# A change to a kernel

A Trainium2 kernel in raw Bass. Each change is traced through the code before it is run; then its result is given, and at the end why.

## The inputs

From the reference program:

~~~python
kernel_name = 'mk_flamingo_gated_d1_seqx_r4_c52ec3'
~~~

The reference program's inputs, by name, type and shape:

~~~text
x: float32 [32, 128, 256]
ctx_1024: float32 [32, 128, 256]
g_xattn: float32 [1]
g_ffn: float32 [1]
L0_xattn_wq_w: float32 [256, 256]
L0_xattn_wq_b: float32 [256]
L0_xattn_wk_w: float32 [256, 256]
L0_xattn_wk_b: float32 [256]
L0_xattn_wv_w: float32 [256, 256]
L0_xattn_wv_b: float32 [256]
L0_xattn_fo_w: float32 [256, 256]
L0_xattn_fo_b: float32 [256]
L0_ffn_weight: float32 [256, 256]
~~~

## The kernel

This version passes the check below. Parts that the changes do not touch are left out, as marked.

~~~python
from contextlib import ExitStack
import concourse.bass as bass
from concourse import mybir
F32 = mybir.dt.float32
F32R = mybir.dt.float32r
ALU = mybir.AluOpType
ACT = mybir.ActivationFunctionType
AX_X = mybir.AxisListType.X
P = 128
HEADS = 16
GROUP = 4
MASKED = -1e30
LN_EPS = 1e-5
TERNARY_EPS = 1e-5
LAG = dict(ln1=0, turn=1, project=5, score=13, value=14, out=20, x1t=21, ffn=22)
CHUNKS = ((0, 1), (2, 3), (4,), (5,))
FIRST = LAG["score"]
AHEAD = 2
C_AHEAD = 2
SLOTS = 26
FREE = 16
SHARED = (*range(14, 23), 24, 26, 28)
SLOW = 26
def gated_block(nc, x, ctx, g_xattn, g_ffn, wq, bq, wk, bk, wv, bv, wo, bo, wf, out, q_dram, k_dram, v_dram,
                attn_dram):
    B, L, D = x.shape
    HD = D // HEADS
    KC = D // P
    NT = B
    NG = NT // GROUP
    N = GROUP * L
    SQ = 4
    R = N // 8
    HV = HD + 1
    assert L == P and D == KC * P and HD == 16 and HEADS == 16 and NT % GROUP == 0 and R == 64
    STEPS = NT + LAG["ffn"] + 1
    OPENED = FIRST - LAG["turn"]
    with ExitStack() as es:
        def sb(name, shape, dt=F32):
            return es.enter_context(nc.sbuf_tensor(name, shape, dt))
        def ps(name):
            return es.enter_context(nc.psum_tensor(name, [P, 512], F32))
        def sem(name):
            return es.enter_context(nc.semaphore(name))
        def sems(name, n):
            return [sem(f"{name}{i}") for i in range(n)]
        x_all = sb("x_all", [P, SLOTS, D])
        c_in = sb("c_in", [P, 4, D])
        xn = sb("xn", [P, 4, D])
        xc_t = sb("xc_t", [P, 2, 2, 2 * KC, N], F32R)
        x1_t = sb("x1_t", [P, 2, 2, KC * L], F32R)
        nat = sb("nat", [P, 6, N])
        q_z = sb("q_z", [P, 2, 2, HEADS, R])
        k_z = sb("k_z", [P, 2, GROUP, HEADS, R])
        v_z = sb("v_z", [P, 2, GROUP, HV, R])
        shifted = sb("shifted", [P, 2, 256])
        probs_t = sb("probs_t", [P, 2, 16, 2, HEADS])
        row_max = sb("row_max", [P, 16])
        recip = sb("recip", [P, 16])
        attn = sb("attn", [P, 256])
        attn_t = sb("attn_t", [P, 2, HEADS, R])
        attn_in = sb("attn_in", [P, 2, KC, N])
        stats1 = sb("stats1", [P, 8, 6])
        mv1 = sb("mv1", [P, 8, 2])
        var1 = sb("var1", [P, 8])
        rstd1 = sb("rstd1", [P, 8])
        mr1 = sb("mr1", [P, 8])
        base1 = sb("base1", [P, 8])
        stats2 = sb("stats2", [P, 2, 6])
        mv2 = sb("mv2", [P, 2, 2])
        var2 = sb("var2", [P, 2])
        rstd2 = sb("rstd2", [P, 2])
        gain2 = sb("gain2", [P, 8])
        neg_half = sb("neg_half", [P, 4])
        ident = sb("ident", [P, P])
        in_class = sb("in_class", [P, 8])
        is_low = sb("is_low", [P, 1])
        half_bias = sb("half_bias", [P, 2])
        wq_t = sb("wq_t", [P, 2, KC, D], F32R)
        wk_t = sb("wk_t", [P, 2, KC, D], F32R)
        wv_t = sb("wv_t", [P, 2, KC, D], F32R)
        wo_t = sb("wo_t", [P, KC * D])
        wf_t = sb("wf_t", [P, KC * D], F32R)
        wt = sb("wt", [P, KC * D])
        bo_gated = sb("bo_gated", [P, D])
        bias_col = sb("bias_col", [P, 3 * KC])
        gates = sb("gates", [P, 2])
        gates_t = sb("gates_t", [P, 2])
        scal = sb("scal", [P, 8])
        p_tr = ps("p_tr")
        p_proj = [ps("p_proj0"), ps("p_proj1")]
        p_score = ps("p_score")
        p_tx = ps("p_tx")
        p_value = ps("p_value")
        p_out = ps("p_out")
        p_ffn = ps("p_ffn")
        p_turn = p_tx[:, 0:256]
        p_abs = p_score[:, 256:257]
        w_loaded = sems("w_loaded", 5)
        bias_loaded = [sem("k_bias_loaded"), sem("v_bias_loaded"), sem("q_bias_loaded")]
        gates_loaded = sem("gates_loaded")
        x_loaded = sems("x_loaded", 8)
        c_loaded = sems("c_loaded", 4)
        y_stored = sems("y_stored", 4)
        nat_written = [sem("k_written"), sem("v_written"), sem("q_written")]
        q_stacked = sems("q_stacked", 2)
        k_stacked = sems("k_stacked", 2)
        v_stacked = sems("v_stacked", 2)
        attn_written = sem("attn_written")
        attn_loaded = sems("attn_loaded", 2)
        q_zeroed = sem("q_zeroed")
        k_zeroed = sems("k_zeroed", 2)
        v_zeroed = sems("v_zeroed", 2)
        v_ones = sems("v_ones", 2)
        const_ready = sem("const_ready")
        ones_ready = sem("ones_ready")
        q_bias_scaled = sem("q_bias_scaled")
        is_low_ready = sem("is_low_ready")
        masks_ready = sem("masks_ready")
        warmed = sem("warmed")
        wo_ordered = sem("wo_ordered")
        w_transposed = sem("w_transposed")
        w_hi = sem("w_hi")
        abs_summed = sem("abs_summed")
        abs_total = sem("abs_total")
        setup_chain = sem("setup_chain")
        w_ready = sem("w_ready")
        wf_ready = sem("wf_ready")
        gates_tanh = sem("gates_tanh")
        bo_ready = sem("bo_ready")
        stats1_done = sem("stats1_done")
        mv1_done = sem("mv1_done")
        var1_done = sem("var1_done")
        rstd1_done = sem("rstd1_done")
        mr1_done = sem("mr1_done")
        base1_done = sem("base1_done")
        stats2_done = sem("stats2_done")
        mv2_done = sem("mv2_done")
        var2_done = sem("var2_done")
        rstd2_done = sem("rstd2_done")
        gain2_done = sem("gain2_done")
        mean_ready = sem("mean_ready")
        wt_ready = sem("wt_ready")
        wt_meant = sem("wt_meant")
        xn_ready = sem("xn_ready")
# ... lines 146 to 150 left out
        projected = sem("projected")
        nat_ready = sem("nat_ready")
        scored = sem("scored")
        max_done = sem("max_done")
        shift_done = sem("shift_done")
        probs_turned = sem("probs_turned")
        exp_done = sem("exp_done")
        value_done = sem("value_done")
        recip_done = sem("recip_done")
        attn_kept = sem("attn_kept")
        attn_turned = sem("attn_turned")
        out_done = sem("out_done")
        x1_ready = sem("x1_ready")
        x1_turned = sem("x1_turned")
        x1_hi = sem("x1_hi")
        x1_lo = sem("x1_lo")
        ffn_done = sem("ffn_done")
        y_ready = sem("y_ready")
        y_scaled = sem("y_scaled")
        y_added = sem("y_added")
        weights = [wk, wv, wq, wo, wf]
        w_raw = [attn_t[:, i // 2, 8 * (i % 2):8 * (i % 2) + 8, :].rearrange("p i r -> p (i r)").rearrange(
            "p (c d) -> p c d", c=KC) for i in range(4)]
        w_raw.append(attn_in[:, 0, 0, :].rearrange("p (c d) -> p c d", c=KC))
        wo_raw = attn_in[:, 0, 1, :].rearrange("p (c d) -> p c d", c=KC)
        w_bank = [p_out, p_ffn, p_value, p_out, p_ffn]
        bo_row = attn
        y_part = xn[:, 0:2, :]
        mean_row = attn_in[:, 1, 0, 0:P]
        ones_f = shifted[:, 0, 0:P]
        q_scale = float(HD) ** -0.5
        KINDS = ((wk_t, 1.0, KC, True), (wv_t, 1.0, KC, False), (wq_t, q_scale, 0, True))
        PAIRS = (("c", 0), ("c", 2), ("c", 4), ("x", 0), ("x", 2), ("c", 6), ("x", 4), ("x", 6))
        PLACES = ((0, 0), (0, 1), (0, 2), (0, 3), (0, 4), (0, 5), (1, 0), (1, 1), (1, 2), (1, 3), (1, 4), (1, 5))
        def place(g, c):
            return PLACES.index((g, c)) if g < 2 else 6 * g + c
        def pair_bank(j):
            return (p_tr, p_score, p_tx)[j % 3]
        def tr_bank(t):
            return {8: p_tx, 10: p_value, 11: p_out}.get(t, p_tr)
        def turns(t):
            return 1 + PAIRS.index(("x", t // 2 * 2)) if t < 8 else t + 1
        def c_turns(t):
            return 1 + PAIRS.index(("c", t // 2 * 2)) if t < 8 else t + 1
        def head_minor(w):
            return w.rearrange("p (c i d) -> p c d i", c=KC, i=HEADS)
        def scratch(dram, g):
            if dram is attn_dram:
                return dram[g:g + 1, :, :].rearrange("a p m -> (a p m)")
            n = NT // 2 // NG
            return dram[n * g:n * g + n, :, :, :].rearrange("a m p r -> (a m p r)")
        def chunk_rows(dram, g, c):
            return scratch(dram, g).rearrange("(k c p r) -> c p k r", k=8, c=KC, r=R)[c, :, :, :]
        def class_rows(dram, g, first, n):
            return scratch(dram, g).rearrange("(n f) -> n f", n=P)[first:first + n, :]
        def row(g, u, sq, x, s2):
            return 16 * sq + 8 * x + 4 * s2 + u if g < NG - 1 else 16 * u + 4 * sq + 2 * x + s2
        def x1t_bank(o):
            return p_tx[:, 256:512] if o < FREE else p_proj[0][:, 0:256]
        def wait_y(engine, f):
            if f in SHARED:
                engine.wait_ge(y_added, SHARED.index(f) + 1)
            else:
                engine.wait_ge(y_ready, f + 1 - sum(1 for n in SHARED if n < f))
        def wait_products(engine, f):
            if f in SHARED:
                engine.wait_ge(y_scaled, SHARED.index(f) + 1)
            else:
                wait_y(engine, f)
        def at(s, stage):
            n = s - LAG[stage]
            if stage in ("x1t", "ffn") and n >= SLOW:
                n = n - 1 if n > SLOW else NT
            return n if 0 <= n < NT else None
        def begun(s, stage):
            return max(0, min(NT, s - LAG[stage] + 1))
        block = es.enter_context(nc.Block())
        @block.sync
        def _(sp):
            def load_x(t):
                if t >= 8:
                    sp.wait_ge(xn_ready, t - 7)
                if t >= SLOTS:
                    sp.wait_ge(y_stored[(t - SLOTS) % 4], 16 * ((t - SLOTS) // 4 + 1))
                sp.dma_start(x_all[:, t % SLOTS, :], x[t, :, :]).then_inc(x_loaded[t % 8], 16)
            def load_c(t):
                if t >= 4:
                    sp.wait_ge(xc_turned, c_turns(t - 4))
                sp.dma_start(c_in[:, t % 4, :], ctx[t, :, :]).then_inc(c_loaded[t % 4], 16)
            def load_weight(i):
                sp.dma_start(w_raw[i], weights[i].rearrange("(c p) d -> p c d", p=P)).then_inc(w_loaded[i], 16)
            def load_bias(i):
                for c in range(KC):
                    b = (bk, bv, bq)[i]
                    if KINDS[i][3]:
                        col = b.rearrange("(i c d a) -> c d i a", c=KC, i=HEADS, a=1)[c, :, :, :]
                    else:
                        col = b[c * P:c * P + P].rearrange("(p a) -> p a", a=1)
                    sp.dma_start(bias_col[:, KC * i + c:KC * i + c + 1], col,
                                 allow_slow_non_contiguous=True).then_inc(bias_loaded[i], 16)
            def load_gates():
                sp.dma_start(bo_row[:, :], bo.rearrange("(a d) -> a d", a=1).to_broadcast([P, D])
                             ).then_inc(gates_loaded, 16)
                for i, g in enumerate((g_xattn, g_ffn)):
                    sp.dma_start(gates[:, i:i + 1],
                                 g.rearrange("(a d) -> a d", a=1).to_broadcast([P, 1])).then_inc(gates_loaded, 16)
            def read_q(g):
                sp.wait_ge(nat_written[2], 32 * (g + 1))
                if g >= 2:
                    sp.wait_ge(scored, GROUP * (g - 1))
                else:
                    sp.wait_ge(q_zeroed, g + 1)
                for a in range(2):
                    sp.dma_start(q_z[64 * a:64 * a + 64, g % 2, a, :, :].rearrange("p i r -> p (i r)"),
                                 class_rows(q_dram, g, 64 * a, 64)).then_inc(q_stacked[g % 2], 16)
            def read_k(g):
                sp.wait_ge(nat_written[0], 32 * (g + 1))
                if g >= 2:
                    sp.wait_ge(scored, GROUP * (g - 1))
                else:
                    sp.wait_ge(k_zeroed[g], 2)
                for b in range(GROUP):
                    for a in range(2):
                        h = 64 * a + 16 * b
                        sp.dma_start(k_z[h:h + 16, g % 2, b, :, :].rearrange("p i r -> p (i r)"),
                                     class_rows(k_dram, g, h, 16)).then_inc(k_stacked[g % 2], 16)
            def read_v(g):
                sp.wait_ge(nat_written[1], 32 * (g + 1))
                if g >= 2:
                    sp.wait_ge(value_done, GROUP * (g - 1))
                else:
                    sp.wait_ge(v_zeroed[g], 2)
                for b in range(GROUP):
                    sp.dma_start(v_z[32 * b:32 * b + 32, g % 2, b, 0:HD, :].rearrange("p d r -> p (d r)"),
                                 class_rows(v_dram, g, 32 * b, 32)).then_inc(v_stacked[g % 2], 16)
            def write_attn(g):
                sp.wait_ge(attn_turned, GROUP * (g + 1))
                sp.dma_start(attn_dram[g, :, :], attn_t[:, g % 2, :, :].rearrange("p i r -> p (i r)")
                             ).then_inc(attn_written, 16)
            def read_attn(g):
                sp.wait_ge(attn_written, 16 * (g + 1))
                if g >= 2:
                    sp.wait_ge(out_done, GROUP * (g - 1))
                for c in range(KC):
                    sp.dma_start(attn_in[:, g % 2, c, :].rearrange("p (k r) -> p k r", r=R),
                                 chunk_rows(attn_dram, g, c)).then_inc(attn_loaded[g % 2], 16)
            def last_rows(u):
                return scratch(attn_dram, NG - 1).rearrange("(u f) -> u f", u=GROUP)[u, :]
            def write_last(u):
                g = NG - 1
                sp.wait_ge(attn_turned, GROUP * g + u + 1)
                sp.dma_start(last_rows(u).rearrange("(p f) -> p f", p=P),
                             attn_t[:, g % 2, 4 * u:4 * u + 4, :].rearrange("p i r -> p (i r)")
                             ).then_inc(attn_written, 16)
            def read_last(u):
                g = NG - 1
                sp.wait_ge(attn_written, 16 * (g + u + 1))
                if u == 0:
                    sp.wait_ge(out_done, GROUP * (g - 1))
                for c in range(KC):
                    sp.dma_start(attn_in[:, g % 2, c, u * P:u * P + P].rearrange("p (k r) -> p k r", k=8),
                                 last_rows(u).rearrange("(k c p r) -> c p k r", k=8, c=KC, p=P)[c, :, :, :]
                                 ).then_inc(attn_loaded[g % 2], 16)
            def store(f):
                wait_y(sp, f)
                sp.dma_start(out[f, :, :], x_all[:, f % SLOTS, :]).then_inc(y_stored[f % 4], 16)
            def step(s):
                a = s - LAG["value"]
                if a >= GROUP and a % GROUP == 0 and a // GROUP < NG:
                    read_attn(a // GROUP - 1)
                if NT - GROUP < a <= NT:
                    read_last(a - 1 - (NT - GROUP))
                if AHEAD <= s + AHEAD < NT:
                    load_x(s + AHEAD)
                if AHEAD <= s + C_AHEAD < NT:
                    load_c(s + C_AHEAD)
                f = at(s - 1, "ffn")
                if f is not None:
                    store(f)
                n = s - LAG["project"]
                if s == FIRST + 1:
                    read_k(1)
                if s == FIRST + 2:
                    read_q(1)
                if s == FIRST + 3:
                    read_v(1)
                if n >= 2 * GROUP and n % GROUP == 3 and n // GROUP < NG:
                    read_k(n // GROUP)
                if n == NT:
                    write_attn(a // GROUP)
                if n >= 3 * GROUP and n % GROUP == 0 and n // GROUP <= NG:
                    read_v(n // GROUP - 1)
                    read_q(n // GROUP - 1)
                if 0 <= a < NT - GROUP and a % GROUP == GROUP - 1 and n != NT:
                    write_attn(a // GROUP)
                elif NT - GROUP <= a < NT:
                    write_last(a - (NT - GROUP))
            load_c(1)
            load_weight(0)
            load_c(3)
            load_x(1)
            load_x(3)
            load_weight(1)
            load_weight(2)
            load_bias(0)
            for t in range(4, 8):
                load_x(t)
            load_c(4)
            load_c(5)
            load_bias(1)
            load_bias(2)
            load_c(6)
            load_c(7)
            load_weight(3)
            load_weight(4)
            load_gates()
            for t in range(8, 13):
                load_x(t)
            read_k(0)
            for t in range(8, 12):
                load_c(t)
            read_q(0)
            load_x(13)
            load_c(12)
            load_c(13)
            read_v(0)
            for t in range(14, FIRST + AHEAD):
                load_x(t)
            load_c(14)
            for s in range(FIRST, STEPS + 1):
                step(s)
            for i in range(4):
                sp.wait_ge(y_stored[i], 16 * (NT // 4))
        @block.gpsimd
        def _(pool):
            pool.memset(ident[:, :], 0.0).then_inc(const_ready, 1)
            pool.memset(neg_half[:, :], -0.5).then_inc(const_ready, 1)
            pool.memset(mean_row[:, :], 1.0 / D).then_inc(mean_ready, 1)
            pool.memset(in_class[:, :], 1.0).then_inc(const_ready, 1)
            pool.wait_ge(const_ready, 3)
            pool.affine_select(out=ident[:, :], in_=ident[:, :], compare_op=ALU.not_equal, fill=1.0, base=0,
                               pattern=[[-1, P]], channel_multiplier=1).then_inc(const_ready, 1)
            pool.affine_select(out=in_class[:, :], in_=in_class[:, :], compare_op=ALU.is_ge, fill=0.0, base=0,
                               pattern=[[-16, 8]], channel_multiplier=1).then_inc(const_ready, 1)
            pool.wait_ge(const_ready, 5)
            pool.affine_select(out=in_class[:, :], in_=in_class[:, :], compare_op=ALU.is_ge, fill=0.0, base=15,
                               pattern=[[16, 8]], channel_multiplier=-1).then_inc(const_ready, 1)
            def fill_q(slot):
                pool.memset(q_z[:, slot, :, :, :], 0.0).then_inc(q_zeroed, 1)
            def fill_k(slot, half):
                pool.memset(k_z[:, slot, 2 * half:2 * half + 2, :, :], 0.0).then_inc(k_zeroed[slot], 1)
            def fill_v(slot, half):
                pool.memset(v_z[:, slot, 2 * half:2 * half + 2, :, :], 0.0).then_inc(v_zeroed[slot], 1)
            def order_wo():
                pool.wait_ge(w_loaded[3], 16)
                nc.gpsimd.tensor_copy(wo_raw.rearrange("p c (d i) -> p c d i", i=HEADS),
                                      w_raw[3].rearrange("p c (i d) -> p c d i", i=HEADS)).then_inc(wo_ordered, 1)
            def spreads1(t, n):
                i = t % 8
                pool.wait_ge(mv1_done, t + n)
                nc.gpsimd.tensor_scalar(var1[:, i:i + n], mv1[:, i:i + n, 1], LN_EPS, None, ALU.add
                                        ).then_inc(var1_done, n)
                pool.wait_ge(var1_done, t + n)
                nc.gpsimd.tensor_tensor(rstd1[:, i:i + n], var1[:, i:i + n], neg_half[:, 0:n], ALU.pow
                                        ).then_inc(rstd1_done, n)
                pool.wait_ge(rstd1_done, t + n)
                if n == 1:
                    nc.gpsimd.tensor_scalar(base1[:, i:i + 1], mv1[:, i, 0:1], rstd1[:, i:i + 1], -1.0, ALU.mult,
                                            ALU.mult).then_inc(base1_done, 1)
                else:
                    nc.gpsimd.tensor_tensor(mr1[:, i:i + n], mv1[:, i:i + n, 0], rstd1[:, i:i + n], ALU.mult
                                            ).then_inc(mr1_done, n)
                    pool.wait_ge(mr1_done, t + n)
                    nc.gpsimd.tensor_scalar(base1[:, i:i + n], mr1[:, i:i + n], -1.0, None, ALU.mult
                                            ).then_inc(base1_done, n)
            def normal1(t):
                i = t % 8
                pool.wait_ge(x_loaded[t % 8], 16 * (t // 8 + 1))
                if t >= 4:
                    pool.wait_ge(xc_turned, turns(t - 4))
                pool.wait_ge(base1_done, t + 1)
                nc.gpsimd.tensor_scalar(xn[:, t % 4, :], x_all[:, t % SLOTS, :], rstd1[:, i:i + 1], base1[:, i:i + 1],
                                        ALU.mult, ALU.add).then_inc(xn_ready, 1)
            def gains2(o):
                i = o % 2
                pool.wait_ge(mv2_done, o + 1)
                nc.gpsimd.tensor_scalar(var2[:, i:i + 1], mv2[:, i, 1:2], LN_EPS, None, ALU.add).then_inc(var2_done, 1)
                pool.wait_ge(var2_done, o + 1)
                nc.gpsimd.tensor_tensor(rstd2[:, i:i + 1], var2[:, i:i + 1], neg_half[:, 0:1], ALU.pow
                                        ).then_inc(rstd2_done, 1)
                if o == 0:
                    pool.wait_ge(setup_chain, 4)
                if o >= 8:
                    wait_y(pool, o - 8)
                pool.wait_ge(rstd2_done, o + 1)
                nc.gpsimd.tensor_tensor(gain2[:, o % 8:o % 8 + 1], rstd2[:, i:i + 1], scal[:, 4:5], ALU.mult
                                        ).then_inc(gain2_done, 1)
            def add_y(f):
                i = SHARED.index(f)
                pool.wait_ge(y_scaled, i + 1)
                nc.gpsimd.tensor_tensor(x_all[:, f % SLOTS, :], x_all[:, f % SLOTS, :], y_part[:, i % 2, :], ALU.add
                                        ).then_inc(y_added, 1)
            def add_bias(o):
                if o == 0:
                    pool.wait_ge(bo_ready, 1)
                pool.wait_ge(xn_ready, o + 1)
                nc.gpsimd.tensor_tensor(x_all[:, o % SLOTS, :], x_all[:, o % SLOTS, :], bo_gated[:, :], ALU.add
                                        ).then_inc(bias_added, 1)
            def step(s):
# ... lines 460 to 466 left out
                o = s + 5 - LAG["out"]
                if 0 <= o < NT:
                    add_bias(o)
                o = at(s, "out")
# ... lines 471 to 485 left out
            spreads1(8, 4)
            for t in range(8, 12):
                normal1(t)
            spreads1(12, 1)
            normal1(12)
            fill_k(1, 0)
            fill_k(1, 1)
            for s in range(FIRST, STEPS):
                step(s)
        @block.scalar
        def _(act):
            def load_c(t):
                act.dma_start(c_in[:, t, :], ctx[t, :, :]).then_inc(c_loaded[t], 16)
            def load_x(t):
                act.dma_start(x_all[:, t, :], x[t, :, :]).then_inc(x_loaded[t], 16)
            def weight_hi(i):
                w, scale, _, minor = KINDS[i]
                act.wait_ge(w_transposed, i + 1)
                src = w_bank[i][:, :]
                to = w[:, 0, :, :].rearrange("p c d -> p (c d)")
                if minor:
                    src = head_minor(src)
                    to = to.rearrange("p (c d i) -> p c d i", c=KC, i=HEADS)
                act.activation(to, src, ACT.Copy, scale=scale).then_inc(w_hi, 1)
            def weights_of():
                act.wait_ge(w_transposed, 4)
                act.activation(wo_t[:, :], w_bank[3][:, :], ACT.Copy).then_inc(w_hi, 1)
                act.wait_ge(w_loaded[4], 16)
                act.activation(wt[:, :],
                               w_raw[4].rearrange("p c d -> p (c d)"), ACT.Abs,
                               accum_out=scal[:, 0:1]).then_inc(abs_summed, 1)
            def gates_of():
                act.wait_ge(gates_loaded, 48)
                act.activation(gates_t[:, :], gates[:, :], ACT.Tanh).then_inc(gates_tanh, 1)
                act.wait_ge(gates_tanh, 1)
                act.activation(bo_gated[:, :], bo_row[:, :], ACT.Copy, scale=gates_t[:, 0:1]).then_inc(bo_ready, 1)
            def write_chunk(g, c):
                act.wait_ge(nat_ready, place(g, c) + 1)
                act.dma_start(chunk_rows((k_dram, v_dram, q_dram)[c // KC], g, c % KC),
                              nat[:, c, :].rearrange("p (k r) -> p k r", r=R)).then_inc(nat_written[c // KC], 16)
            def keep_chunk(g, c):
                i = place(g, c)
                act.wait_ge(projected, i + 1)
                if g == 0:
                    if c // KC < 2:
                        act.wait_ge(bias_loaded[c // KC], 16 * KC)
                    else:
                        act.wait_ge(q_bias_scaled, 1)
                if g > 0:
                    act.wait_ge(nat_written[c // KC], 32 * g)
                src, to = p_proj[i % 2][:, :], nat[:, c, :]
                if g < NG - 1:
                    y = 16 if KINDS[c // KC][3] else 8
                else:
                    y = 4 if KINDS[c // KC][3] else 2
                src = src.rearrange("p (w h y) -> p h w y", h=8, y=y)
                to = to.rearrange("p (h w y) -> p h w y", h=8, y=y)
                act.activation(to, src, ACT.Identity, bias=bias_col[:, c:c + 1]).then_inc(nat_ready, 1)
                write_chunk(g, c)
            def pair_hi(j):
                what, t = PAIRS[j]
                b = 0 if what == "x" else KC
                act.wait_ge(xc_turned, j + 1)
                to = xc_t[:, t // GROUP, 0, b:b + KC, t % GROUP * L:t % GROUP * L + 2 * L]
                act.activation(to.rearrange("p k (t l) -> p k t l", t=2),
                               pair_bank(j)[:, :].rearrange("p (t k l) -> p k t l", t=2, k=KC), ACT.Copy
                               ).then_inc(xc_hi, 1)
            def tile_hi(t):
                g, o = t // GROUP, t % GROUP * L
                act.wait_ge(xc_turned, t + 1)
                if g >= 2:
                    act.wait_ge(projected, 6 * (g - 1))
                act.activation(xc_t[:, g % 2, 0, :, o:o + L], tr_bank(t)[:, :].rearrange("p (b l) -> p b l", b=2 * KC),
                               ACT.Copy).then_inc(xc_hi, 1)
            def scale_y(f):
                i = SHARED.index(f)
                act.wait_ge(ffn_done, f + 1)
                act.wait_ge(gain2_done, f + 1)
                if i >= 2:
                    act.wait_ge(y_added, i - 1)
                act.activation(y_part[:, i % 2, :], p_ffn[:, 0:D], ACT.Copy, scale=gain2[:, f % 8:f % 8 + 1]
                               ).then_inc(y_scaled, 1)
            def step(s):
# ... lines 569 to 572 left out
                if o is not None:
                    act.wait_ge(x1_turned, o + 1)
                    if o >= 2:
                        act.wait_ge(ffn_done, o - 1)
                    act.activation(x1_t[:, o % 2, 0, :], x1t_bank(o), ACT.Copy).then_inc(x1_hi, 1)
                t = at(s, "turn")
                if t is not None:
# ... lines 580 to 629 left out
        def _(dve):
            def fill_v(slot, half):
                dve.memset(v_z[:, slot, 2 * half:2 * half + 2, :, :], 0.0).then_inc(v_zeroed[slot], 1)
            def ones_v(slot):
                dve.wait_ge(v_zeroed[slot], 2)
                for b in range(GROUP):
                    dve.memset(v_z[32 * b:32 * b + 32, slot, b, HD, :], 1.0).then_inc(v_ones[slot], 1)
            def weight_lo(i):
                w, scale, _, minor = KINDS[i]
                dve.wait_ge(w_hi, i + 1)
                for kc in range(KC):
                    src = w_bank[i][:, kc * D:kc * D + D]
                    hi, lo = w[:, 0, kc, :], w[:, 1, kc, :]
                    if minor:
                        src = src.rearrange("p (i d) -> p d i", i=HEADS)
                        hi, lo = (v.rearrange("p (d i) -> p d i", i=HEADS) for v in (hi, lo))
                    dve.scalar_tensor_tensor(out=lo, in0=src, scalar=scale, in1=hi.bitcast(F32),
                                             op0=ALU.mult, op1=ALU.subtract).then_inc(w_ready, 1)
            def scale_q_bias():
                dve.wait_ge(bias_loaded[2], 16 * KC)
                dve.tensor_scalar(bias_col[:, 2 * KC:3 * KC], bias_col[:, 2 * KC:3 * KC], q_scale, None, ALU.mult
                                  ).then_inc(q_bias_scaled, 1)
            def masks():
                dve.wait_ge(const_ready, 6)
                dve.tensor_reduce(is_low[:, :], in_class[:, :].rearrange("p (b s) -> p s b", s=2)[:, 1:2, :], AX_X,
                                  ALU.add).then_inc(is_low_ready, 1)
                dve.wait_ge(is_low_ready, 1)
                dve.tensor_scalar(half_bias[:, 0:1], is_low[:, :], MASKED, None, ALU.mult).then_inc(masks_ready, 1)
                dve.tensor_scalar(half_bias[:, 1:2], is_low[:, :], -1.0, -MASKED, ALU.add, ALU.mult
                                  ).then_inc(masks_ready, 1)
            def mean_abs():
                dve.wait_ge(abs_total, 1)
                dve.tensor_scalar(scal[:, 1:2], p_abs, 1.0 / (D * D), TERNARY_EPS, ALU.mult, ALU.max
                                  ).then_inc(setup_chain, 1)
            def ternary(part):
                above, below = x1_t[:, 0, :, :], x1_t[:, 1, :, :]
                above, below = (v.rearrange("p x d -> p (x d)") for v in (above, below))
                if part == 0:
                    dve.wait_ge(gates_tanh, 1)
                    dve.wait_ge(setup_chain, 1)
                    dve.tensor_scalar(scal[:, 2:3], scal[:, 1:2], 0.5, None, ALU.mult).then_inc(setup_chain, 1)
                    dve.tensor_scalar(scal[:, 3:4], scal[:, 1:2], -0.5, None, ALU.mult).then_inc(setup_chain, 1)
                    dve.tensor_tensor(scal[:, 4:5], scal[:, 1:2], gates_t[:, 1:2], ALU.mult).then_inc(setup_chain, 1)
                elif part == 1:
                    dve.wait_ge(setup_chain, 4)
                    dve.wait_ge(w_transposed, 5)
                    dve.tensor_scalar(above, w_bank[4][:, :], scal[:, 2:3], None, ALU.is_gt).then_inc(setup_chain, 1)
                elif part == 2:
                    dve.tensor_scalar(below, w_bank[4][:, :], scal[:, 3:4], None, ALU.is_lt).then_inc(setup_chain, 1)
                elif part == 3:
                    dve.wait_ge(setup_chain, 6)
                    dve.tensor_tensor(wt[:, :], above.bitcast(F32), below.bitcast(F32), ALU.subtract).then_inc(wt_ready, 1)
                else:
                    dve.wait_ge(wt_meant, 1)
                    dve.tensor_tensor(wf_t[:, :].rearrange("p (c d) -> p c d", c=KC),
                                      wt[:, :].rearrange("p (c d) -> p c d", c=KC),
                                      p_ffn[:, 0:D].rearrange("p (a d) -> p a d", a=1).to_broadcast([P, KC, D]),
                                      ALU.subtract).then_inc(wf_ready, 1)
            def statistics1(t, n):
                for u in range(t, t + n):
                    dve.wait_ge(x_loaded[u % 8], 16 * (u // 8 + 1))
                    if u >= 8:
                        dve.wait_ge(mv1_done, u - 7)
                    dve.bn_stats(stats1[:, u % 8, :], x_all[:, u % SLOTS, :]).then_inc(stats1_done, 1)
                dve.wait_ge(stats1_done, t + n)
                for u in range(t, t + n):
                    if u >= 8:
                        dve.wait_ge(xn_ready, u - 7)
                    dve.bn_aggr(mv1[:, u % 8, :], stats1[:, u % 8, :]).then_inc(mv1_done, 1)
            def pair_lo(j):
                what, t = PAIRS[j]
                b = 0 if what == "x" else KC
                dve.wait_ge(xc_hi, j + 1)
                part = [xc_t[:, t // GROUP, i, b:b + KC, t % GROUP * L:t % GROUP * L + 2 * L].rearrange(
                    "p k (t l) -> p k t l", t=2) for i in range(2)]
                dve.tensor_tensor(part[1], pair_bank(j)[:, :].rearrange("p (t k l) -> p k t l", t=2, k=KC),
                                  part[0].bitcast(F32), ALU.subtract).then_inc(xc_lo, 1)
            def tile_parts(t):
                g, o = t // GROUP, t % GROUP * L
                dve.wait_ge(xc_turned, t + 1)
                dve.wait_ge(projected, place(0, 5) + 1)
                dve.tensor_copy(xc_t[:, g % 2, 0, :, o:o + L], tr_bank(t)[:, :].rearrange("p (b l) -> p b l", b=2 * KC)
                                ).then_inc(opened_hi, 1)
                dve.wait_ge(opened_hi, t - 7)
                low_part(t)
            def tile_lo(t):
                dve.wait_ge(xc_hi, len(PAIRS) + t - OPENED + 1)
                low_part(t)
            def low_part(t):
                g, o = t // GROUP, t % GROUP * L
                dve.tensor_tensor(xc_t[:, g % 2, 1, :, o:o + L], tr_bank(t)[:, :].rearrange("p (b l) -> p b l", b=2 * KC),
                                  xc_t[:, g % 2, 0, :, o:o + L].bitcast(F32), ALU.subtract).then_inc(xc_lo, 1)
            def step(s):
                f = at(s - 1, "ffn")
                if f is not None and f not in SHARED:
                    dve.wait_ge(ffn_done, f + 1)
                    dve.wait_ge(gain2_done, f + 1)
                    dve.scalar_tensor_tensor(out=x_all[:, f % SLOTS, :], in0=p_ffn[:, 0:D],
                                             scalar=gain2[:, f % 8:f % 8 + 1],
                                             in1=x_all[:, f % SLOTS, :], op0=ALU.mult, op1=ALU.add).then_inc(y_ready, 1)
                t = at(s, "ln1")
                if t is not None:
# ... lines 732 to 744 left out
                if v is not None:
# ... lines 746 to 750 left out
                    dve.tensor_tensor(attn[:, :].rearrange("p (k d) -> p k d", d=HD), out3[:, :, 0:HD],
                                      recip[:, :].rearrange("p (k a) -> p k a", a=1).to_broadcast([P, 16, HD]),
                                      ALU.mult).then_inc(attn_kept, 1)
                o = at(s, "x1t")
                if o is not None:
                    dve.wait_ge(x1_hi, o + 1)
                    dve.tensor_tensor(x1_t[:, o % 2, 1, :], x1t_bank(o), x1_t[:, o % 2, 0, :].bitcast(F32),
                                      ALU.subtract).then_inc(x1_lo, 1)
                if v is not None:
# ... lines 760 to 763 left out
                    if g >= 2:
                        dve.wait_ge(attn_written, 16 * (g - 1))
                    if g < NG - 1:
                        to = attn_t[:, g % 2, :, :].rearrange("p i (b l z u) -> p u z b l i", b=GROUP, l=2, z=2)
# ... lines 768 to 775 left out
                if o is not None:
                    dve.wait_ge(out_done, o + 1)
                    dve.wait_ge(bias_added, o + 1)
                    dve.scalar_tensor_tensor(out=x_all[:, o % SLOTS, :], in0=p_out[:, 0:D], scalar=gates_t[:, 0:1],
                                             in1=x_all[:, o % SLOTS, :], op0=ALU.mult, op1=ALU.add).then_inc(x1_ready, 1)
                    dve.wait_ge(x1_ready, o + 1)
                    if o >= 2:
# ... lines 783 to 819 left out
        def _(pe):
            def turn_weight(i):
                pe.wait_ge(w_loaded[i], 16)
                if i == 3:
                    pe.wait_ge(wo_ordered, 1)
                w = wo_raw if i == 3 else w_raw[i]
                for kc in range(KC):
                    for oc in range(KC):
                        o = kc * D + oc * P
                        last = pe.transpose(w_bank[i][:, o:o + P], w[:, oc, kc * P:kc * P + P], ident[:, :])
                last.then_inc(w_transposed, 1)
            def scores(e):
# ... lines 832 to 849 left out
            def turn_probs(s, e):
                pe.wait_ge(shift_done, e + 1)
                if e >= 1:
                    pe.wait_ge(exp_done, 2 * e)
                else:
                    pe.wait_ge(xc_lo, 9)
                if begun(s, "x1t") > 0:
                    pe.wait_ge(x1_lo, min(begun(s, "x1t"), FREE))
                for s2 in range(2):
                    last = pe.transpose(p_turn[:, P * s2:P * s2 + P], shifted[:, e % 2, P * s2:P * s2 + P], ident[:, :])
                last.then_inc(probs_turned, 1)
            def values(v):
# ... lines 862 to 881 left out
            PARTS = ((0, 0), (0, 1), (1, 0))
            OPENING_PARTS = ((0, 0), (1, 0), (0, 1))
            def warm(n):
                pe.wait_ge(ones_ready, 1)
                for _ in range(n):
                    pe.matmul(p_proj[1][:, 0:P], ones_f[:, :], ones_f[:, :], start=True, stop=True)
            def project(g, c):
# ... lines 889 to 891 left out
                if g >= 2:
                    if c == 0:
                        pe.wait_ge(xc_lo, GROUP * (g + 1))
                elif c % KC == 0:
                    pe.wait_ge(xc_hi, (c_turns if c < 2 * KC else turns)(GROUP * g + 3))
                if i >= 2:
# ... lines 898 to 911 left out
            def turn_pair(j):
# ... lines 913 to 917 left out
                for u in range(t, t + 2):
# ... lines 919 to 924 left out
                    for kc in range(KC):
                        o = (u - t) * KC * L + kc * L
                        last = pe.transpose(pair_bank(j)[:, o:o + L], src[:, kc * P:kc * P + P], ident[:, :])
                last.then_inc(xc_turned, 1)
            def turn_tile(t):
                pe.wait_ge(xn_ready, t + 1)
                pe.wait_ge(c_loaded[t % 4], 16 * (t // 4 + 1))
                if t == 10:
                    pe.wait_ge(w_ready, 3 * KC)
                elif t == 11:
                    pe.wait_ge(w_hi, 4)
                else:
                    pe.wait_ge(xc_lo, {8: 6, 9: 7, OPENED: 10}.get(t, t))
                for i in range(2 * KC):
                    src = xn[:, t % 4, i * P:i * P + P] if i < KC else c_in[:, t % 4, (i - KC) * P:(i - KC) * P + P]
                    last = pe.transpose(tr_bank(t)[:, i * L:(i + 1) * L], src, ident[:, :])
                last.then_inc(xc_turned, 1)
            def mean_weights():
                pe.wait_ge(mean_ready, 1)
                pe.wait_ge(wt_ready, 1)
                for kc in range(KC):
                    last = pe.matmul(p_ffn[:, 0:D], mean_row[:, :], wt[:, kc * D:(kc + 1) * D], start=(kc == 0),
                                     stop=(kc == KC - 1))
                last.then_inc(wt_meant, 1)
            def sum_abs():
                pe.wait_ge(abs_summed, 1)
                pe.wait_ge(ones_ready, 1)
                pe.wait_ge(xc_lo, len(PAIRS))
                pe.matmul(p_abs, ones_f[:, :], scal[:, 0:1], start=True, stop=True).then_inc(abs_total, 1)
            def step(s):
                e = at(s, "score")
                if e is not None:
                    scores(e)
                v = at(s, "value")
                if v is not None:
                    values(v)
                o = at(s, "x1t")
                if o is not None:
                    pe.wait_ge(x1_ready, o + 1)
                    if o >= 1:
                        pe.wait_ge(x1_lo, o)
                    if o < FREE:
                        pe.wait_ge(exp_done, 2 * begun(s - 1, "score"))
                    elif o == FREE:
                        pe.wait_ge(nat_ready, 6 * NG - 1)
                    for kc in range(KC):
                        last = pe.transpose(x1t_bank(o)[:, kc * L:(kc + 1) * L], x_all[:, o % SLOTS, kc * P:kc * P + P], ident[:, :])
                    last.then_inc(x1_turned, 1)
                t = at(s, "turn")
                if t is not None:
                    turn_tile(t)
                late = at(s, "x1t") is not None and at(s, "x1t") >= FREE
                if late and e is not None:
                    turn_probs(s, e)
                o = at(s, "out")
                if o is not None:
                    g, q = o // GROUP, o % GROUP
                    if g == NG - 1:
                        pe.wait_ge(attn_loaded[g % 2], 16 * KC * (g // 2 + q + 1))
                    elif q == 0:
                        pe.wait_ge(attn_loaded[g % 2], 16 * KC * (g // 2 + 1))
                    if o >= 1:
                        pe.wait_ge(x1_ready, o)
                    else:
                        pe.wait_ge(wf_ready, 1)
                    for kc in range(KC):
                        last = pe.matmul(p_out[:, 0:D], attn_in[:, g % 2, kc, q * P:q * P + P],
                                         wo_t[:, kc * D:(kc + 1) * D], start=(kc == 0), stop=(kc == KC - 1))
                    last.then_inc(out_done, 1)
                n = at(s, "project")
                chunks = () if n is None else CHUNKS[n % GROUP]
                for c in chunks[:1]:
                    project(n // GROUP, c)
                if not late and e is not None:
                    turn_probs(s, e)
                for c in chunks[1:]:
                    project(n // GROUP, c)
                f = at(s, "ffn")
                if f is not None:
                    pe.wait_ge(x1_lo, f + 1)
                    if f >= 1:
                        wait_products(pe, f - 1)
                    for kc in range(KC):
                        for part in range(2):
                            last = pe.matmul(p_ffn[:, 0:D], x1_t[:, f % 2, part, kc * L:(kc + 1) * L],
                                             wf_t[:, kc * D:(kc + 1) * D], start=(kc + part == 0),
                                             stop=(kc == KC - 1 and part == 1))
# ... lines 1012 to 1051 left out
_INS = ["x", "ctx_1024", "g_xattn", "g_ffn", "L0_xattn_wq_w", "L0_xattn_wq_b", "L0_xattn_wk_w", "L0_xattn_wk_b",
        "L0_xattn_wv_w", "L0_xattn_wv_b", "L0_xattn_fo_w", "L0_xattn_fo_b", "L0_ffn_weight"]
def kernel(**inputs):
# ... lines 1055 to 1059 left out
    for name in _INS:
        a = _np.ascontiguousarray(inputs[name])
        arrays[f"in_{name}"] = a
        args.append(nc.dram_tensor(f"in_{name}", a.shape, mybir.dt.from_np(a.dtype), kind="ExternalInput").ap())
    args.append(nc.dram_tensor("out_x", inputs["x"].shape, F32, kind="ExternalOutput").ap())
    batches, tokens, dim = inputs["x"].shape
    for name, shape in (("q", (batches // 2, 4 * dim // P, P, tokens // 2)),
# ... lines 1067 to 1069 left out
        args.append(nc.dram_tensor(f"scratch_{name}", shape, F32, kind="Internal").ap())
# ... lines 1071 to 1074 left out
~~~

## The check

Each version is built for the chip and then run in the instruction-level simulator with its race detector on. The run must end, and the outputs must be finite and agree with the reference within bounds. A version can fail by a data race, a semaphore race, a deadlock, NaN or inf, wrong values, a read of memory that it has not written, or a refusal by the build. The simulator fills memory that was never written with NaN and refuses most reads of bytes that still belong to an earlier tile.

## Change 1, to the kernel above

~~~diff
--- before.py
+++ after.py
@@ -81,7 +81,7 @@
         wv_t = sb("wv_t", [P, 2, KC, D], F32R)
         wo_t = sb("wo_t", [P, KC * D])
         wf_t = sb("wf_t", [P, KC * D], F32R)
-        wt = sb("wt", [P, KC * D])
+        wt = sb("wt", [P, KC * D], F32R)
         bo_gated = sb("bo_gated", [P, D])
         bias_col = sb("bias_col", [P, 3 * KC])
         gates = sb("gates", [P, 2])
@@ -107,6 +107,8 @@
         k_stacked = sems("k_stacked", 2)
         v_stacked = sems("v_stacked", 2)
         attn_written = sem("attn_written")
+        last_written = sems("last_written", GROUP)
+        last_loaded = sems("last_loaded", GROUP)
         attn_loaded = sems("attn_loaded", 2)
         q_zeroed = sem("q_zeroed")
         k_zeroed = sems("k_zeroed", 2)
@@ -176,7 +178,8 @@
         w_bank = [p_out, p_ffn, p_value, p_out, p_ffn]
         bo_row = attn
         y_part = xn[:, 0:2, :]
-        mean_row = attn_in[:, 1, 0, 0:P]
+        mean_row = x1_t[:, 0, 0, 0:P]
+        wf_abs = attn_in[:, 1, 1, :]
         ones_f = shifted[:, 0, 0:P]
         q_scale = float(HD) ** -0.5
         KINDS = ((wk_t, 1.0, KC, True), (wv_t, 1.0, KC, False), (wq_t, q_scale, 0, True))
@@ -301,16 +304,16 @@
                 sp.wait_ge(attn_turned, GROUP * g + u + 1)
                 sp.dma_start(last_rows(u).rearrange("(p f) -> p f", p=P),
                              attn_t[:, g % 2, 4 * u:4 * u + 4, :].rearrange("p i r -> p (i r)")
-                             ).then_inc(attn_written, 16)
+                             ).then_inc(last_written[u], 16)
             def read_last(u):
                 g = NG - 1
-                sp.wait_ge(attn_written, 16 * (g + u + 1))
+                sp.wait_ge(last_written[u], 16)
                 if u == 0:
                     sp.wait_ge(out_done, GROUP * (g - 1))
                 for c in range(KC):
                     sp.dma_start(attn_in[:, g % 2, c, u * P:u * P + P].rearrange("p (k r) -> p k r", k=8),
                                  last_rows(u).rearrange("(k c p r) -> c p k r", k=8, c=KC, p=P)[c, :, :, :]
-                                 ).then_inc(attn_loaded[g % 2], 16)
+                                 ).then_inc(last_loaded[u], 16)
             def store(f):
                 wait_y(sp, f)
                 sp.dma_start(out[f, :, :], x_all[:, f % SLOTS, :]).then_inc(y_stored[f % 4], 16)
@@ -318,8 +321,12 @@
                 a = s - LAG["value"]
                 if a >= GROUP and a % GROUP == 0 and a // GROUP < NG:
                     read_attn(a // GROUP - 1)
+                if a == NT - 1:
+                    write_last(GROUP - 1)
                 if NT - GROUP < a <= NT:
                     read_last(a - 1 - (NT - GROUP))
+                if NT - GROUP < a < NT - 1:
+                    write_last(a - (NT - GROUP))
                 if AHEAD <= s + AHEAD < NT:
                     load_x(s + AHEAD)
                 if AHEAD <= s + C_AHEAD < NT:
@@ -343,8 +350,8 @@
                     read_q(n // GROUP - 1)
                 if 0 <= a < NT - GROUP and a % GROUP == GROUP - 1 and n != NT:
                     write_attn(a // GROUP)
-                elif NT - GROUP <= a < NT:
-                    write_last(a - (NT - GROUP))
+                elif a == NT - GROUP:
+                    write_last(0)
             load_c(1)
             load_weight(0)
             load_c(3)
@@ -366,9 +373,9 @@
             load_gates()
             for t in range(8, 13):
                 load_x(t)
-            read_k(0)
             for t in range(8, 12):
                 load_c(t)
+            read_k(0)
             read_q(0)
             load_x(13)
             load_c(12)
@@ -385,7 +392,6 @@
         def _(pool):
             pool.memset(ident[:, :], 0.0).then_inc(const_ready, 1)
             pool.memset(neg_half[:, :], -0.5).then_inc(const_ready, 1)
-            pool.memset(mean_row[:, :], 1.0 / D).then_inc(mean_ready, 1)
             pool.memset(in_class[:, :], 1.0).then_inc(const_ready, 1)
             pool.wait_ge(const_ready, 3)
             pool.affine_select(out=ident[:, :], in_=ident[:, :], compare_op=ALU.not_equal, fill=1.0, base=0,
@@ -511,7 +517,7 @@
                 act.wait_ge(w_transposed, 4)
                 act.activation(wo_t[:, :], w_bank[3][:, :], ACT.Copy).then_inc(w_hi, 1)
                 act.wait_ge(w_loaded[4], 16)
-                act.activation(wt[:, :],
+                act.activation(wf_abs,
                                w_raw[4].rearrange("p c d -> p (c d)"), ACT.Abs,
                                accum_out=scal[:, 0:1]).then_inc(abs_summed, 1)
             def gates_of():
@@ -679,10 +685,12 @@
                 elif part == 3:
                     dve.wait_ge(setup_chain, 6)
                     dve.tensor_tensor(wt[:, :], above.bitcast(F32), below.bitcast(F32), ALU.subtract).then_inc(wt_ready, 1)
+                    dve.wait_ge(wt_ready, 1)
+                    dve.tensor_scalar(mean_row, ident[:, :], 0.0, 1.0 / D, ALU.mult, ALU.add).then_inc(mean_ready, 1)
                 else:
                     dve.wait_ge(wt_meant, 1)
                     dve.tensor_tensor(wf_t[:, :].rearrange("p (c d) -> p c d", c=KC),
-                                      wt[:, :].rearrange("p (c d) -> p c d", c=KC),
+                                      wt[:, :].bitcast(F32).rearrange("p (c d) -> p c d", c=KC),
                                       p_ffn[:, 0:D].rearrange("p (a d) -> p a d", a=1).to_broadcast([P, KC, D]),
                                       ALU.subtract).then_inc(wf_ready, 1)
             def statistics1(t, n):
@@ -980,7 +988,7 @@
                 if o is not None:
                     g, q = o // GROUP, o % GROUP
                     if g == NG - 1:
-                        pe.wait_ge(attn_loaded[g % 2], 16 * KC * (g // 2 + q + 1))
+                        pe.wait_ge(last_loaded[q], 16 * KC)
                     elif q == 0:
                         pe.wait_ge(attn_loaded[g % 2], 16 * KC * (g // 2 + 1))
                     if o >= 1:
~~~

### Trace

1. Diff in order.
- `wt` becomes F32R, same bytes.
- New semaphores `last_written` ×4 and `last_loaded` ×4.
- `mean_row` moves from `attn_in[:, 1, 0, 0:P]` to `x1_t[:, 0, 0, 0:P]`; new view `wf_abs = attn_in[:, 1, 1, :]`.
- `write_last(u)` increments `last_written[u]`; `read_last(u)` waits for it and increments `last_loaded[u]`.
- SP `step`: the `write_last` calls are placed differently.
- SP opening: `read_k(0)` goes after `load_c(8..11)`.
- Pool loses the `mean_row` memset with its `mean_ready` increment.
- ACT's Abs writes `wf_abs`, not `wt`.
- DVE part 3 gains a wait and a `tensor_scalar` into `mean_row`; part 4 reads `wt` through a bitcast.
- PE's out stage waits `last_loaded[q]` at 16*KC for the last group.

2. `wt` as F32R. Writers now: only part 3's `dve.tensor_tensor(wt[:, :], above.bitcast(F32), below.bitcast(F32), ALU.subtract)`, whose output is the F32R tile itself, so the values are produced under that dtype. Could ACT's Abs still leave plain F32 in it? No, that output moved. Readers: the mean matmul and part 4, which bitcasts to F32. The values are -1, 0 and 1, so any rounding leaves them exact. No SBUF growth.

3. Dtype pairing in `mean_weights`: stationary `mean_row[:, :]` comes from `x1_t` (F32R), moving `wt` is F32R. They match. Its shape is 128×128 stationary and D = 256 moving columns (HD == 16, HEADS == 16), into `p_ffn[:, 0:D]`, half a bank. 1/256 is a power of two, so also exact.

4. Who writes `mean_row` before PE reads it? Part 3: `dve.tensor_scalar(mean_row, ident[:, :], 0.0, 1.0 / D, ALU.mult, ALU.add)` gives 0·ident + 1/256 on all 128 columns. `mean_ready` receives exactly one increment and PE waits for 1. An F32R output of `tensor_scalar` already occurs in part 1 with `above`, and F32 input from SBUF is legal for VectorE.

5. Is `mean_row` inside live data when written? `above = x1_t[:, 0, :, :]` covers it. The subtract reads `above`; the new write comes after `dve.wait_ge(wt_ready, 1)`, which the subtract raises at completion. Part 1's write of `above` is closed by `setup_chain` 6: 1 (`mean_abs`) + 3 + 1 + 1 = 6. Nothing later reads `above` as a mask.

6. Is `ident` complete and visible to DVE? Pool writes it by memset, then `affine_select`. DVE's `mean_abs` waits `abs_total`, raised by PE after `pe.wait_ge(xc_lo, len(PAIRS))`; those eight pairs went through PE transposes that read `ident`, so whatever orders PE after the identity also orders DVE. `masks` also waits `const_ready` 6. Where each is called lies in omitted lines, but `setup_chain` 6 in part 3 requires `mean_abs` to have run. A NaN in `ident` would survive 0·x, yet the same chain excludes unwritten bytes.

7. When is `x1_t[:, 0, 0, :]` overwritten by real data? ACT for o = 0 waits `x1_turned` 1. That needs `x1_ready` 1, then `out_done` 1, which PE issues after `pe.wait_ge(wf_ready, 1)`, raised by part 4 after `wt_meant` 1, the end of the mean matmul. So the stationary read is finished; WAR is ordered.

8. `p_ffn` in the mean stage: parts 1 and 2 read it as `w_bank[4]`, and the matmul waits `wt_ready`, downstream of `setup_chain` 6. No bank overlap. Part 4 reads it after `wt_meant`.

9. `wf_abs`: N = 4·128 = 512 and KC·D = 2·256 = 512, equal. It is disjoint from `w_raw[4]` (`attn_in[:, 0, 0, :]`) and `wo_raw` (`attn_in[:, 0, 1, :]`). The accumulator still goes to `scal[:, 0:1]`. Can `read_attn(1)` DMA into `attn_in[:, 1]` while Abs writes? That read waits `attn_written` 32, hence attention copies made for real tiles. Do those follow Abs? `abs_summed` → PE → `abs_total` → DVE → `setup_chain` → `wf_ready`, and `read_attn(1)` is for group 1. The printed order is weaker here if part 0 were run after group 1's turn, but PE's out(0) at step 20 needs `wf_ready`, while `write_attn(1)` sits at a = 7, step 21. PE values for tile 7 (step 21) come after out(0) in PE order, and attn turning follows them. Ordered.

10. Removed Pool memset: its neighbours wait `const_ready` 3, made of ident, neg_half and in_class. `mean_ready` was separate, so 3, 5 and 6 still add up.

11. SP tail, taking NT = 32 (`SHARED` reaches 28, NT divisible by 4), NG = 8. a = 28: `read_attn(6)`, later `write_last(0)`. a = 29: `read_last(0)`, `write_last(1)`. a = 30: `read_last(1)`, `write_last(2)`. a = 31: `write_last(3)`, `read_last(2)`. a = 32: `read_last(3)`. Each runs once, each write before its read.

12. Does the earlier `write_last` block SP in a cycle? At a = 31, s = 45, it waits `attn_turned` 32, for tile 31 whose value stage is step 45. The out stage there is o = 25, needing group 6 loaded at a = 28. `read_last(2)` is needed only at o = 30, step 50. `load_x` ended at s = 29, and `read_v(7)`, `read_q(7)` at n = 32, s = 37. Stores delayed behind it feed only `y_stored`, whose remaining waiter is SP's end. No cycle.

13. New counts. `last_written[u]`: one DMA, 16. `last_loaded[u]`: KC = 2 DMAs, 32; PE waits 16*KC = 32, so only full completion passes, as the DMA page requires. The old shared count let later DMAs fill in; this is stricter.

14. Do remaining `attn_written` waits still reach their values? Seven `write_attn` give 112. `read_attn(6)` waits 112; DVE for g = 7 waits 16·6 = 96. Reached. `attn_loaded[1]` for groups 1, 3, 5 reaches 96, the g = 5 wait.

15. Overwrite of `attn_in[:, 1]` by `read_last(0)`: `out_done` 24 covers group 5, whose loads PE had awaited. Later u inherit the SP wait.

16. `read_k(0)` move: `load_c(8..11)` wait `xc_turned` c_turns(4) = 3, 3, then 6, 6. Do those need `k_stacked`? Its use is in scores, partly left out, and scores also need `read_q(0)`, which already followed these loads. No new cycle, and its own waits on `nat_written[0]` and `k_zeroed` travel with it.

17. Semaphore total: about 100 including eight new, under the 256 on the core, of which some are reserved.

18. No fault emerges. The riskiest new access is `mean_row` in `x1_t`; `dve.wait_ge(wt_ready, 1)` closes its start and `pe.wait_ge(wf_ready, 1)` its end. Residual doubt lies in omitted driver order. The version is expected to pass.

Verdict before the run: it passes the check (chance of passing: 88 in 100).

### Result

The version passed the check. It also gave the right result on a Trainium2 chip.

## Why change 1 passed

A near version failed with a semaphore race:

~~~text
SemaphoreRace: SP (I-444) waits for semaphore $134 attn_written >= 160, which can be met by SP (I-438) (incremented it to 160) and also by SP (I-442) (incremented it to 176): on hardware the wait may pass after either.
~~~

From that version to this one:

~~~diff
--- before.py
+++ after.py
@@ -108,4 +108,6 @@
         v_stacked = sems("v_stacked", 2)
         attn_written = sem("attn_written")
+        last_written = sems("last_written", GROUP)
+        last_loaded = sems("last_loaded", GROUP)
         attn_loaded = sems("attn_loaded", 2)
         q_zeroed = sem("q_zeroed")
@@ -303,8 +305,8 @@
                 sp.dma_start(last_rows(u).rearrange("(p f) -> p f", p=P),
                              attn_t[:, g % 2, 4 * u:4 * u + 4, :].rearrange("p i r -> p (i r)")
-                             ).then_inc(attn_written, 16)
+                             ).then_inc(last_written[u], 16)
             def read_last(u):
                 g = NG - 1
-                sp.wait_ge(attn_written, 16 * (g + u + 1))
+                sp.wait_ge(last_written[u], 16)
                 if u == 0:
                     sp.wait_ge(out_done, GROUP * (g - 1))
@@ -312,5 +314,5 @@
                     sp.dma_start(attn_in[:, g % 2, c, u * P:u * P + P].rearrange("p (k r) -> p k r", k=8),
                                  last_rows(u).rearrange("(k c p r) -> c p k r", k=8, c=KC, p=P)[c, :, :, :]
-                                 ).then_inc(attn_loaded[g % 2], 16)
+                                 ).then_inc(last_loaded[u], 16)
             def store(f):
                 wait_y(sp, f)
@@ -987,5 +989,5 @@
                     g, q = o // GROUP, o % GROUP
                     if g == NG - 1:
-                        pe.wait_ge(attn_loaded[g % 2], 16 * KC * (g // 2 + q + 1))
+                        pe.wait_ge(last_loaded[q], 16 * KC)
                     elif q == 0:
                         pe.wait_ge(attn_loaded[g % 2], 16 * KC * (g // 2 + 1))
~~~

SP is where it could most easily have broken. At `a == NT - 1` it now issues `write_last(GROUP - 1)` before `read_last(a - 1 - (NT - GROUP))`, that is `write_last(3)` before `read_last(2)`. The line that keeps this right is `sp.wait_ge(last_written[u], 16)`: only the single DMA of `write_last(u)` increments `last_written[u]`.

The near version kept `attn_written` for all of them. With g = 7, `16 * (g + u + 1)` for u = 2 is 160, the value in the message. Likely I-438 is the DMA of `write_last(2)` (count to 160), I-442 that of `write_last(3)` (to 176), and I-444 the wait in `read_last(2)`.

The kernel before the change also shared the count. It was protected by order: `read_last(u)` was issued before `write_last(u+1)`, so at each wait the increments issued added up to exactly the waited value.

The rule comes from the message, and the Trainium skill's DMA page agrees: two DMAs in flight on one semaphore can fill each other's count. On a chip the near version's `read_last(2)` could then read DRAM rows not yet written (not run). Another new access, `mean_row` in `x1_t`, is held by `dve.wait_ge(wt_ready, 1)` before the write and `pe.wait_ge(wf_ready, 1)` before reuse.

The trace in hindsight. The forecast was right. Step 13 decided it, with step 11's order: one DMA per `last_written[u]`, 16. Step 11 listed `write_last(3)` ahead of `read_last(2)` but did not say that this makes the shared count racy.

Step 13 is false for `attn_written` in "The old shared count let later DMAs fill in": before the change, at the wait for u = 2, the issued increments were 7 + 3 = 10 DMAs, exactly 160. Only the new order adds an eleventh, 176.

The message's 160 confirms g = 7, so the NT = 32 inferred in step 11 holds. Step 6 and the part of step 9 on attention turning rested partly on left-out lines; the pass shows no fault there. Step 16 left `scores` open, and the pass shows no deadlock.

To carry over. When a change issues a later DMA before the wait for an earlier one, add up all increments then issued on that semaphore. If they exceed the waited value, and the later DMA's increment is not ordered after the increments that the wait counts, the wait does not show that the earlier DMA has landed: give each DMA in flight its own semaphore, or keep the later DMA behind the wait.
